# A change to a kernel

A Trainium2 kernel in raw Bass. Each change is traced through the code before it is run; then its result is given, and at the end why.

## The inputs

From the reference program:

~~~python
kernel_name = 'mk_prb_d1_jaxref_r8_0ba156'
~~~

The reference program's inputs, by name, type and shape:

~~~text
L0_attn_X: float32 [2, 1024, 256]
L0_attn_W_in: float32 [256, 768]
L0_attn_b_in: float32 [768]
L0_attn_W_out: float32 [256, 256]
L0_attn_b_out: float32 [256]
L0_attn_gamma: float32 [256]
L0_attn_beta: float32 [256]
L0_ffn_gate_w: float32 [16, 256]
L0_ffn_w_gate: float32 [16, 256, 176]
L0_ffn_w_up: float32 [16, 256, 176]
L0_ffn_w_down: float32 [16, 176, 256]
L0_ffn_sw_gate: float32 [256, 352]
L0_ffn_sw_up: float32 [256, 352]
L0_ffn_sw_down: float32 [352, 256]
~~~

## The kernel

This version passes the check below. Parts that the changes do not touch are left out, as marked.

~~~python
from contextlib import ExitStack
import concourse.bass as bass
from concourse import mybir
P = 128
TOKENS, D, BATCH = 2048, 256, 2
TILES = TOKENS // P
G = 4
GROUPS = TILES // G
TILES_B = TILES // BATCH
DC = D // P
ROT = D // 2
HALF = ROT // 2
E, TOP, CAP = 16, 4, 128
I = 176
I2 = I - P
UP2 = 64
IP = 96
GU = 2 * P + UP2 + I2
VR = D + E
VRK = VR + D
IS = 352
SC = [P, P, IS - 2 * P]
ROW = D + E
SLOT_A, SLOT_B = 8, 16
EPS = 1e-5
WARM_UP = 5
XW = D + 2
INV, RSTD = 0, D + 1
RANK_OFF = 64 - 15 / 32
ROUND = 12582912.0
XG = 6
LOADS = ((0, 2), (2, 4), (4, 8), (8, 12), (12, 16))
ROOTS = ((0, 2), (2, 4), (4, 6), (6, 8), (8, 12), (12, 16))
KEY_STEPS = ((), (), (), (), (), (), (), (0,), (1,), (2,), (3,), (4,), (5,), (6,), (), (7,))
KEYS_IN = 8
CHOSEN, NO_LOGIT = -3e38, 3e38
FILL = (("S", 0, 2), ("D", 0, 0), ("D", 0, 1), ("S", 1, 0), ("S", 1, 1), ("S", 1, 2), ("D", 1, 0), ("D", 1, 1),
        ("S", 2, 0), ("S", 2, 1), None, ("S", 2, 2), ("D", 2, 0), ("D", 2, 1), ("S", 3, 0), ("S", 3, 1),
        ("S", 3, 2), ("D", 3, 0), ("D", 3, 1))
KEYS = ((), (0,), (1, 2), (3, 4), (5,), (6,), (7,), (8, 9), (10, 11), (12,), (13,), (14,), (15,), (), (), ())
SUMS = {9: 0, 14: 1}
M_BANK = (7, 4)
SQUARES = ("", "V4 V5 V6 V7", "K4 K5 K6 K7", "V8 V9 V10", "V11 K8 K9", "K10 K11", "V12 V13 V14", "V15 K12 K13", "K14 K15") + ("",) * 7
WEIGHTS = {1: 0, 3: 1, 6: 2, 9: 3}
MIX_BANK = (2, 3, 5, 1, 2, 3, 5, 1, 4, 0, 2, 3, 5, 1, 4, 0)
F32 = mybir.dt.float32
F32R = mybir.dt.float32r
F16 = mybir.dt.float16
BF16 = mybir.dt.bfloat16
I32 = mybir.dt.int32
U32 = mybir.dt.uint32
ALU = mybir.AluOpType
ACT = mybir.ActivationFunctionType
AX = mybir.AxisListType
C_ID = 0
C_C0 = C_ID + P
C_C2 = C_C0 + P
C_EXP = C_C2 + P
C_ASEL = C_EXP + E
C_TOK = C_ASEL + SLOT_A
C_SPARE = C_TOK + TILES
C_ALL = C_SPARE + 1
H_TRI = 0
H_ONE = H_TRI + P
H_EXP = H_ONE + P
H_IB = H_EXP + E
H_IA = H_IB + SLOT_B * E
H_OFF = H_IA + SLOT_A * E
H_ALL = H_OFF + 1
def layer(nc, x, w_in, bias, b_out, wq_t, w_out, gb, gam_row, bet_row, w_gu, w_dn, sw_gu, sw_last, sw_d, trig, consts, halfs, out):
    ctx = ExitStack()
    with ctx:
        def sb(name, shape, dt=F32):
            return ctx.enter_context(nc.sbuf_tensor(name, shape, dt))
        def sem(name):
            return ctx.enter_context(nc.semaphore(name))
        def sems(name, n):
            return [sem(f"{name}{i}") for i in range(n)]
        rows = nc.dram_tensor("rows", (TOKENS + CAP, ROW), F32, kind="Internal").ap()
        ysum = nc.dram_tensor("ysum", (TOKENS + CAP, D), F32, kind="Internal").ap()
        cst, hst = sb("cst", [P, C_ALL]), sb("hst", [P, H_ALL], F16)
# ... lines 82 to 88 left out
        one_col, expo = sb("one_col", [P, 1]), sb("expo", [P, G, 2])
# ... lines 90 to 100 left out
        xn_all = sb("xn_all", [P, TILES, XW])
        sh = xn_all[:, :, 1:D + 1]
        xt_all = sb("xt_all", [P, TILES, 2, DC, P], F32R)
        vr_all = sb("vr_all", [P, TILES, VR])
        st6, mv, rr, vv, nm = sb("st6", [P, G, 6]), sb("mv", [P, TILES, 2]), sb("rr", [P, TILES]), sb("vv", [P, TILES]), sb("nm", [P, TILES])
        pw, s2 = sb("pw", [P, TILES, 2]), sb("s2", [P, TILES])
        nrm, wprod, wtok = sb("nrm", [P, TILES, 2]), sb("wprod", [P, TILES]), sb("wtok", [P, TILES])
        junk = sb("junk", [P, 4, D], BF16)
        acc = sb("acc", [P, BATCH, 2 * D])
        zero = acc[:, :, :].rearrange("p b n -> p (b n)")[:, 0:ROW]
        cs, acol = sb("cs", [P, BATCH, 4]), sb("acol", [P, BATCH, DC])
        mx, left = sb("mx", [P, TILES, TOP + 8]), sb("left", [P, TILES, E])
        mask16 = sb("mask16", [P, TILES, E], F16)
        ex, em, wd = sb("ex", [P, TILES, E]), sb("em", [P, 2 * G, E]), sb("wd", [P, TILES, E])
        zsum, esum, einv = sb("zsum", [P, TILES]), sb("esum", [P, TILES]), sb("einv", [P, TILES])
        ra, rb = sb("ra", [P, G, E], F16), sb("rb", [P, G, E], F16)
        diag, tb = sb("diag", [P, SLOT_B, E]), sb("tb", [P, SLOT_B])
        spread = sb("spread", [P, SLOT_A, SLOT_B], F16)
        one_junk = sb("one_junk", [P, 1])
        slot_e, idx = sb("slot_e", [P, E]), sb("idx", [P, E], I32)
# ... lines 121 to 144 left out
        bank = [ctx.enter_context(nc.psum_tensor(f"bank{i}", [P, 512], F32)) for i in range(8)]
        def f(ap):
            return ap.bitcast(F32)
# ... lines 148 to 166 left out
            sem(n) for n in ("rank_done", "ra_done", "rb_done", "hot_done", "oat_done", "oat_pool", "table_done"))
        wd_chain, wd_done, tb_chain, spread_done, slot_done, idx_done = (
            sem(n) for n in ("wd_chain", "wd_done", "tb_chain", "spread_done", "slot_done", "idx_done"))
        xt_e, xgt_done, gu_done, silu_done, mid_done, d_done, eo_done, scat_done = (
            sem(n) for n in ("xt_e", "xgt_done", "gu_done", "silu_done", "mid_done", "d_done", "eo_done", "scat_done"))
        sh_done, sg_done, sm_done, hi_m, lo_m, dn_done, kept = (
            sem(n) for n in ("sh_done", "sg_done", "sm_done", "hi_m", "lo_m", "dn_done", "kept"))
        vsq_done, ksq_done, wp_done, w_done, prod_done, tab_done, acc_done = (
            sem(n) for n in ("vsq_done", "ksq_done", "wp_done", "w_done", "prod_done", "tab_done", "acc_done"))
        red_done, cs_done, comb_done, acol_done, aw_done, m_done, m_hi, m_lo = (
            sem(n) for n in ("red_done", "cs_done", "comb_done", "acol_done", "aw_done", "m_done", "m_hi", "m_lo"))
        s2_done, att_done, half_done, ot_pool, ot_dve = (
            sem(n) for n in ("s2_done", "att_done", "half_done", "ot_pool", "ot_dve"))
        y_in, out_sent = sems("y_in", GROUPS), sems("out_sent", 2 * GROUPS)
        x_v = x.rearrange("b (t p) d -> p (b t) d", p=P)
        x_rows = x.rearrange("b s d -> (b s) d")
        out_v = out.rearrange("b (t p) d -> p (b t) d", p=P)
        rows_v = rows.rearrange("(t p) d -> p t d", p=P)
        ysum_v = ysum.rearrange("(t p) d -> p t d", p=P)
        w_v = w_in.rearrange("(c p) n -> p c n", p=P)
        def unit_bank(n):
            return (6, 2)[n % 2] if n <= E else n - 11
        def load_of(t):
            return next(k for k, (a, b) in enumerate(LOADS) if a <= t < b)
        def los_of(t):
            return t + 1 if t < 2 else 2 + t // 2
        block = ctx.enter_context(nc.Block())
        def mm3(dst, lt_hi, lt_lo, r_hi, r_lo, start, stop):
            nc.tensor.matmul(dst, lt_hi, r_hi, start=start, stop=False)
            nc.tensor.matmul(dst, lt_hi, r_lo, start=False, stop=False)
            return nc.tensor.matmul(dst, lt_lo, r_hi, start=False, stop=stop)
        @block.sync
        def _(sp):
            def load_x(k):
                a, b = LOADS[k]
                sp.dma_start(x_all[:, a:b, :], x_v[:, a:b, :]).then_inc(x_in[k], 16)
            def save_xn(g):
                if g == 0:
                    sp.wait_ge(first_done, 2)
                sp.wait_ge(norm_done, G * g + G - 2)
                sp.dma_start(rows_v[:, G * g:G * g + G, 0:D], sh[:, G * g:G * g + G, :]).then_inc(xn_saved, 16)
            def load_expert(e):
                j = e % G
                sp.dma_start(wgu[:, j, :, :], w_gu[e, :, :].rearrange("(c p) n -> p c n", p=P)).then_inc(ew_in[j], 16)
                sp.dma_start(wdn[:, j, 0, :], w_dn[e, 0:P, :]).then_inc(ew_in[j], 16)
                sp.dma_start(wdn[0:I2, j, 1, :], w_dn[e, P:I, :]).then_inc(ew_in[j], 16)
# ... lines 213 to 217 left out
            load_x(3)
            sp.dma_start(cst[:, P:C_ALL], consts[:, P:C_ALL]).then_inc(cst_in, 16)
            sp.dma_start(hst[:, :], halfs).then_inc(cst_in, 16)
            load_x(4)
# ... lines 222 to 252 left out
            for e in range(G, E):
                sp.wait_ge(gu_done, e - G + 1)
                sp.wait_ge(d_done, e - G + 1)
                load_expert(e)
            sp.wait_ge(acc_done, TILES)
            sp.wait_ge(scat_done, 16 * E)
            for g in (2, 3, 0, 1):
                sp.dma_start(yin[:, g * G:(g + 1) * G, :], ysum_v[:, g * G:(g + 1) * G, :]).then_inc(y_in[g], 16)
            for t in range(0, 2 * G, 2):
                if t < G:
                    sp.wait_ge(ot_dve, 2)
                else:
                    sp.wait_ge(ot_pool, t + 2)
# ... lines 266 to 312 left out
            def tokens_half(g):
                pool.wait_ge(hot_done, 2 * g + 1)
                pool.wait_ge(table_done, g - 1)
                for j in (2, 3):
                    t = G * g + j
                    nc.gpsimd.tensor_scalar(oat[:, g % 2, j, :], oa[:, g % 2, j, :], cst[:, C_TOK + t:C_TOK + t + 1], 0.0, ALU.mult, ALU.add).then_inc(oat_pool, 1)
# ... lines 319 to 342 left out
            def query_weights():
                pool.wait_ge(bq_done, 1)
                nc.gpsimd.tensor_tensor(wqt[:, :, :], wqt[:, :, :], gam_b.unsqueeze(1).to_broadcast([P, DC, D]), ALU.mult).then_inc(wq_done, 1)
                pool.wait_ge(wq_done, 1)
                nc.gpsimd.tensor_tensor(wqt[:, :, 1:D], wqt[:, :, 1:D], wqt[:, :, 0:1].to_broadcast([P, DC, D - 1]), ALU.subtract).then_inc(wq_done, 1)
                pool.wait_ge(wq_done, 2)
                pool.wait_ge(bqc_done, 1)
                nc.gpsimd.tensor_copy(wqt[:, :, 0], bqc[:, :]).then_inc(wq_done, 1)
            def gather(e):
                if e >= XG:
                    pool.wait_ge(eo_done, e - XG + 1)
                nc.gpsimd.indirect_dma_start(out=xg[:, e % XG, :], out_offset=None, in_=rows,
                                             in_offset=bass.IndirectOffsetOnAxis(ap=idx[:, e:e + 1], axis=0)).then_inc(gath[e % XG], 16)
            def scatter(e):
                pool.wait_ge(eo_done, e + 1)
                if e:
                    pool.wait_ge(scat_done, 16 * e)
                nc.gpsimd.indirect_dma_start(out=ysum, out_offset=bass.IndirectOffsetOnAxis(ap=idx[:, e:e + 1], axis=0),
                                             in_=eo[:, e % G, :], in_offset=None, compute_op=ALU.add).then_inc(scat_done, 16)
            def weights(k):
                a, b = G * k, G * k + G
                pool.wait_ge(vsq_done, b)
                pool.wait_ge(ksq_done, b)
                nc.gpsimd.tensor_tensor(wprod[:, a:b], nrm[:, a:b, 0], nrm[:, a:b, 1], ALU.mult).then_inc(wp_done, 1)
                pool.wait_ge(wp_done, k + 1)
                nc.gpsimd.tensor_tensor(wtok[:, a:b], wprod[:, a:b], expo[:, :, 1], ALU.pow).then_inc(w_done, 1)
# ... lines 369 to 384 left out
            def add_y(t):
                pool.wait_ge(y_in[t // G], 16)
                nc.gpsimd.tensor_tensor(sh[:, t, :], sh[:, t, :], yin[:, t, :], ALU.add).then_inc(ot_pool, 1)
# ... lines 388 to 394 left out
        def _(act):
# ... lines 396 to 400 left out
            def weights_hi(k, cs_, n, after):
                act.wait_ge(wf_done, after)
                nc.scalar.activation(wkvr_s[:, cs_, 0, n], wf[:, cs_, n], ACT.Copy).then_inc(whi_done, 1)
            def hi_one(t):
                act.wait_ge(t_done, t + 1)
                nc.scalar.activation(xt_all[:, t, 0, :, :], bank[t][:, 0:D].rearrange("p (c n) -> p c n", c=DC), ACT.Copy).then_inc(hi_done, 1)
            def hi_pair(u):
                act.wait_ge(t_done, u + 2)
                nc.scalar.activation(xt_all[:, 2 * u:2 * u + 2, 0, :, :].rearrange("p t c n -> p t (c n)"),
                                     bank[(u + 1) % 2][:, :].rearrange("p (t n) -> p t n", t=2), ACT.Copy).then_inc(hi_done, 1)
            def keep_values(t):
                act.wait_ge(vr_done, t + 1)
                nc.scalar.activation(vr_all[:, t, :], bank[2 + t % 2][:, 0:VR], ACT.Copy).then_inc(v_kept, 1)
            def keep_keys(i):
                act.wait_ge(k_done, i + 1)
                nc.scalar.activation(k_all[:, i, :], bank[4 + i % 2][:, 0:D], ACT.Copy).then_inc(k_kept, 1)
            def tokens_of(g):
                act.wait_ge(hot_done, 2 * g + 1)
                if g >= 2:
                    act.wait_ge(table_done, g - 1)
                for j in range(G if g < 2 else 2):
                    t = G * g + j
                    nc.scalar.activation(oat[:, g % 2, j, :], oa[:, g % 2, j, :], ACT.Copy, scale=cst[:, C_TOK + t:C_TOK + t + 1]).then_inc(oat_done, 1)
            def exps(a, b):
                act.wait_ge(exs_done, b // G)
                nc.scalar.activation(ex[:, a:b, :], ex[:, a:b, :], ACT.Exp).then_inc(exp_done, 1)
            def square(t, keys):
                if t >= 2:
                    act.wait_ge(ksq_done if keys else vsq_done, t - 1)
                if keys:
                    nc.scalar.activation(junk[:, t % 2, :], k_all[:, t, :], ACT.Square, accum_out=nrm[:, t, 0:1]).then_inc(ksq_done, 1)
                else:
                    nc.scalar.activation(junk[:, 2 + t % 2, :], vr_all[:, t, 0:D], ACT.Square, accum_out=nrm[:, t, 1:2]).then_inc(vsq_done, 1)
            def shared_weights_hi(c):
                act.wait_ge(swf_done, c + 1)
                cols = slice(c * P, c * P + SC[c])
                nc.scalar.activation(sw_v[:, :, 0, :, cols], sw[:, :, :, cols], ACT.Copy).then_inc(sw_hi, 1)
# ... lines 438 to 469 left out
            act.wait_ge(table_set, 1)
            nc.scalar.activation(one_junk[:, :], one_col[:, :], ACT.Silu).then_inc(table_set, 1)
            def shared(q, pair):
                g, c = q // 3, q % 3
                n, k = SC[c], q % 2
                if q >= 2:
                    act.wait_ge(sm_done, q - 1)
                act.wait_ge(sh_done, q + 1)
                nc.scalar.activation(sg[0:n, k, :], bank[pair][0:n, :], ACT.Silu).then_inc(sg_done, 1)
            def shared_hi(q):
                g, c = q // 3, q % 3
                n, k = SC[c], q % 2
                act.wait_ge(sm_done, q + 1)
                if g:
                    act.wait_ge(dn_done, 2 * g)
                nc.scalar.activation(smid_s[0:n, c, 0, :], smid[0:n, k, :], ACT.Copy).then_inc(hi_m, 1)
            def evac(e):
                if e >= 2:
                    act.wait_ge(gu_done, e - 1)
                act.wait_ge(xt_e, e + 1)
                nc.scalar.activation(xgt[:, e % 2, :, :], bank[4][:, 0:D].rearrange("p (c n) -> p c n", c=DC), ACT.Copy).then_inc(xgt_done, 1)
            def silu(e):
                k = e % 2
                if e >= 2:
                    act.wait_ge(mid_done, 2 * (e - 1))
                act.wait_ge(gu_done, e + 1)
                nc.scalar.activation(sil[:, k, 0, :], bank[k][:, 0:P], ACT.Silu).then_inc(silu_done, 1)
                nc.scalar.activation(sil[0:I2, k, 1, :], bank[k][0:I2, 2 * P:3 * P], ACT.Silu).then_inc(silu_done, 1)
            def weigh(e):
                j = e % G
                if e >= G:
                    act.wait_ge(scat_done, 16 * (e - G + 1))
                if e == 2:
                    act.wait_ge(bq_done, 1)
                if e == 3:
                    act.wait_ge(wq_done, 1)
                act.wait_ge(d_done, e + 1)
                nc.scalar.activation(eo[:, j, :], bank[5][:, 0:D], ACT.Copy, scale=xg[:, e % XG, D + e:D + e + 1]).then_inc(eo_done, 1)
            def scaled_out(b):
                act.wait_ge(acol_done, 2 * b + 2)
                act.wait_ge(mix_in, 32)
                for c in range(DC):
                    nc.scalar.activation(aw[:, b, c, :], wo[:, c, :], ACT.Copy, scale=acol[:, b, c:c + 1]).then_inc(aw_done, 1)
            def mix_hi(b):
                act.wait_ge(k_done, TILES)
                act.wait_ge(mb_done, b + 1)
                nc.scalar.activation(m_s[:, b, :, 0, :], bank[M_BANK[b]][:, :].rearrange("p (c n) -> p c n", c=DC), ACT.Copy).then_inc(m_hi, 1)
            evac(0)
            shared(0, 0)
# ... lines 519 to 556 left out
        def _(dve):
            def stats(a, b):
# ... lines 559 to 567 left out
                if b == ROOTS[k][1]:
                    a = ROOTS[k][0]
                    dve.wait_ge(ag_done, b)
                    nc.vector.tensor_scalar(pw[:, a:b, 1], mv[:, a:b, 1], EPS, None, ALU.add).then_inc(ve_done, 1)
                    dve.wait_ge(ve_done, k + 1)
                    nc.vector.reciprocal(rr[:, a:b], pw[:, a:b, 1]).then_inc(rr_done, 1)
            def first_tiles():
                a, b = ROOTS[0]
                dve.wait_ge(rr_done, 1)
                nc.vector.tensor_tensor(vv[:, a:b], mv[:, a:b, 1], rr[:, a:b], ALU.mult).then_inc(vv_done, 1)
                dve.wait_ge(vv_done, 1)
                nc.vector.tensor_scalar(pw[:, a:b, 0], vv[:, a:b], EPS, None, ALU.add).then_inc(v2_done, 1)
                dve.wait_ge(pow_done, 1)
                for t in range(a, b):
                    nc.vector.tensor_scalar(sh[:, t, :], x_all[:, t, :], mv[:, t, 0:1], xn_all[:, t, RSTD:RSTD + 1],
                                            ALU.subtract, ALU.mult).then_inc(first_done, 1)
            def lo_one(t):
                dve.wait_ge(hi_done, t + 1)
                nc.vector.tensor_tensor(xt_all[:, t, 1, :, :], bank[t][:, 0:D].rearrange("p (c n) -> p c n", c=DC),
                                        f(xt_all[:, t, 0, :, :]), ALU.subtract).then_inc(lo_done, 1)
            def lo_pair(u):
                dve.wait_ge(hi_done, u + 2)
                pair = slice(2 * u, 2 * u + 2)
                nc.vector.tensor_tensor(xt_all[:, pair, 1, :, :].rearrange("p t c n -> p t (c n)"),
                                        bank[(u + 1) % 2][:, :].rearrange("p (t n) -> p t n", t=2),
                                        f(xt_all[:, pair, 0, :, :]).rearrange("p t c n -> p t (c n)"), ALU.subtract).then_inc(lo_done, 1)
            def largest(t):
                dve.wait_ge(v_kept, t + 1)
                if t == 0:
                    dve.wait_ge(ones_set, 8)
                nc.vector.max(mx[:, t, TOP:TOP + 8], vr_all[:, t, D:VR]).then_inc(mx_done, 1)
                dve.wait_ge(mx_done, t + 1)
                if t == TILES - 1:
                    below_top(GROUPS - 1)
                nc.vector.match_replace(left[:, t, :], mx[:, t, 0:8], vr_all[:, t, D:VR], CHOSEN).then_inc(left_done, 1)
            def below_top(g):
                grp = slice(G * g, G * g + G)
                nc.vector.tensor_tensor(ex[:, grp, :], vr_all[:, grp, D:VR], mx[:, grp, TOP:TOP + 1].to_broadcast([P, G, E]), ALU.subtract).then_inc(exs_done, 1)
            def choose(g):
                grp = slice(G * g, G * g + G)
                if g < GROUPS - 1:
                    below_top(g)
                dve.wait_ge(left_done, G * g + G)
                nc.vector.tensor_tensor(mask16[:, grp, :], left[:, grp, :], vr_all[:, grp, D:VR], ALU.not_equal).then_inc(mask_done, 1)
# ... lines 612 to 644 left out
            def fold(c, cols, row):
                n = cols.stop - cols.start
                nc.vector.scalar_tensor_tensor(wf[:, c, cols], wi[:, c, cols], gam[:, c:c + 1], row[:, 0:n], ALU.mult, ALU.subtract).then_inc(wf_done, 1)
            def shared_fold(c):
                dve.wait_ge(sw_in, 64)
                cols = slice(c * P, c * P + SC[c])
                nc.vector.tensor_tensor(sw[:, :, :, cols], sw[:, :, :, cols], sw_b[:, :, cols].unsqueeze(1).to_broadcast([P, DC, 2, SC[c]]),
                                        ALU.subtract).then_inc(swf_done, 1)
            def shared_rest(c):
                dve.wait_ge(sw_hi, c + 1)
                cols = slice(c * P, c * P + SC[c])
                nc.vector.tensor_tensor(sw_v[:, :, 1, :, cols], sw[:, :, :, cols], f(sw_v[:, :, 0, :, cols]), ALU.subtract).then_inc(sw_lo, 1)
            def down_rest():
                dve.wait_ge(swd_hi, 2)
                nc.vector.tensor_tensor(swd_s[:, 0:2, 1, :], swd[:, :, :], f(swd_s[:, 0:2, 0, :]), ALU.subtract).then_inc(swd_lo, 1)
                nc.vector.tensor_tensor(swd_s[0:SC[2], 2, 1, :], swd_2[0:SC[2], :], f(swd_s[0:SC[2], 2, 0, :]), ALU.subtract).then_inc(swd_lo, 1)
            def query_bias():
                dve.wait_ge(gr_in, 48)
                pq = ph[:, 3, :].rearrange("p (c n) -> p c n", c=DC)
                nc.vector.tensor_tensor(pq, wqt[:, :, :], bet_b.unsqueeze(1).to_broadcast([P, DC, D]), ALU.mult).then_inc(bq_done, 1)
                dve.wait_ge(bq_done, 1)
                nc.vector.tensor_reduce(bqs[:, :], pq, axis=AX.X, op=ALU.add).then_inc(bq_done, 1)
                dve.wait_ge(bq_done, 2)
                nc.vector.tensor_tensor(bqc[:, :], bqs[:, :], bq, ALU.add).then_inc(bqc_done, 1)
# ... lines 669 to 684 left out
            for t in range(TILES):
# ... lines 686 to 698 left out
                if t == 5:
                    stats(14, 16)
                    dve.wait_ge(whi_done, 3)
                    nc.vector.tensor_tensor(wkvr_s[:, :, 1, VR:VRK], wf[:, :, VR:VRK], f(wkvr_s[:, :, 0, VR:VRK]), ALU.subtract).then_inc(klo_done, 1)
                if t == 9:
                    shared_fold(0)
# ... lines 705 to 713 left out
            weights(3 * G, TILES)
            dve.wait_ge(table_done, GROUPS)
            nc.vector.tensor_tensor(diag[:, :, :], bank[6][:, 0:E * SLOT_B].rearrange("p (b e) -> p b e", e=E),
                                    cst[:, C_EXP:C_EXP + E].unsqueeze(1).to_broadcast([P, SLOT_B, E]), ALU.mult).then_inc(tb_chain, 1)
            dve.wait_ge(tb_chain, 1)
            nc.vector.tensor_reduce(tb[:, :], diag[:, :, :], axis=AX.X, op=ALU.add).then_inc(tb_chain, 1)
            dve.wait_ge(tb_chain, 2)
            nc.vector.tensor_tensor(spread[:, :, :], tb[:, :].unsqueeze(1).to_broadcast([P, SLOT_A, SLOT_B]),
                                    cst[:, C_ASEL:C_ASEL + SLOT_A].unsqueeze(2).to_broadcast([P, SLOT_A, SLOT_B]), ALU.mult).then_inc(spread_done, 1)
            dve.wait_ge(slot_done, 1)
            nc.vector.tensor_scalar(slot_e[:, :], bank[6][:, 256:256 + E], 0.0, cst[:, C_SPARE:C_SPARE + 1], ALU.is_equal, ALU.mult).then_inc(tb_chain, 1)
            dve.wait_ge(tb_chain, 3)
            nc.vector.scalar_tensor_tensor(idx[:, :], bank[6][:, 256:256 + E], -1.0, slot_e[:, :], ALU.add, ALU.add).then_inc(idx_done, 1)
            for c in (1, 2):
                shared_fold(c)
# ... lines 729 to 731 left out
            def shared_mid(q, pair):
                n, k = SC[q % 3], q % 2
                if q >= 2:
                    dve.wait_ge(lo_m, q - 1)
                dve.wait_ge(sg_done, q + 1)
                nc.vector.tensor_tensor(smid[0:n, k, :], sg[0:n, k, :], bank[pair + 1][0:n, :], ALU.mult).then_inc(sm_done, 1)
            def shared_lo(q):
                n, k = SC[q % 3], q % 2
                dve.wait_ge(hi_m, q + 1)
                nc.vector.tensor_tensor(smid_s[0:n, q % 3, 1, :], smid[0:n, k, :], f(smid_s[0:n, q % 3, 0, :]), ALU.subtract).then_inc(lo_m, 1)
            def keep(n):
                g, q = FILL[n][1], FILL[n][2]
                dve.wait_ge(xn_saved, 16 * GROUPS)
                dve.wait_ge(dn_done, 2 * g + q + 1)
                pair = slice(g * G + 2 * q, g * G + 2 * q + 2)
                nc.vector.tensor_tensor(sh[:, pair, :], sh[:, pair, :], bank[unit_bank(n)][:, :].rearrange("p (j n) -> p j n", j=2), ALU.add).then_inc(kept, 1)
            def gated(e):
                k = e % 2
                if e >= 2:
                    dve.wait_ge(d_done, e - 1)
                else:
                    dve.wait_ge(tails_set, 3)
                dve.wait_ge(silu_done, 2 * e + 2)
                nc.vector.tensor_tensor(mid[:, k, 0, :], sil[:, k, 0, :], bank[k][:, P:2 * P], ALU.mult).then_inc(mid_done, 1)
                nc.vector.tensor_tensor(mid[0:I2, k, 1, :], sil[0:I2, k, 1, :], bank[k][UP2:UP2 + I2, 2 * P:3 * P], ALU.mult).then_inc(mid_done, 1)
            def products(i):
                j = i % 4
                k_, v_ = k_all[:, i, :], vr_all[:, i, 0:D]
                if i >= 4:
                    dve.wait_ge(acc_done, i - 3)
                v2 = v_[:, 0:ROT].rearrange("p (a n) -> p a n", a=2)[:, ::-1, :]
                nc.vector.tensor_tensor(ph[:, j, D + ROT:2 * D].rearrange("p (a n) -> p a n", a=2),
                                        k_[:, 0:ROT].rearrange("p (a n) -> p a n", a=2), v2, ALU.mult).then_inc(prod_done, 1)
                nc.vector.tensor_tensor(ph[:, j, 0:D], k_, v_, ALU.mult).then_inc(prod_done, 1)
            def rotate(i):
                j = i % 4
                dve.wait_ge(trg_in, 16)
                dve.wait_ge(prod_done, 2 * i + 2)
                pxy = ph[:, j, :].rearrange("p (a n) -> p a n", n=ROT)[:, 0:4:3, :]
                nc.vector.tensor_tensor(ph[:, j, D:2 * D].rearrange("p (a n) -> p a n", a=2), pxy,
                                        trg[:, i % TILES_B, :].rearrange("p (a n) -> p a n", a=2), ALU.mult).then_inc(tab_done, 1)
            def accumulate(i):
                b = i // TILES_B
                if i:
                    dve.wait_ge(acc_done, i)
                dve.wait_ge(tab_done, i + 1)
                dve.wait_ge(w_done, i // G + 1)
                nc.vector.scalar_tensor_tensor(acc[:, b, :], ph[:, i % 4, :], wtok[:, i:i + 1], acc[:, b, :], ALU.mult, ALU.add).then_inc(acc_done, 1)
            def sums(b):
                dve.wait_ge(red_done, b + 1)
                nc.vector.tensor_copy(cs[:, b, :], bank[4][:, 0:4]).then_inc(cs_done, 1)
            def columns(b):
                dve.wait_ge(comb_done, b + 1)
                nc.vector.tensor_scalar(acol[:, b, 0:1], bank[5][:, 4:5], 0.5, None, ALU.add).then_inc(acol_done, 1)
                nc.vector.tensor_scalar(acol[:, b, 1:2], cs[:, b, 1:2], 0.5, 0.5, ALU.mult, ALU.add).then_inc(acol_done, 1)
            def add_bout(b):
                dve.wait_ge(mix_in, 32)
                dve.wait_ge(m_done, b * DC + 2)
                row = bank[M_BANK[b]][0:1, 0:D]
                nc.vector.tensor_tensor(row, row, bout_row[:, :], ALU.add).then_inc(mb_done, 1)
            def mix_lo(b):
                dve.wait_ge(m_hi, b + 1)
                nc.vector.tensor_tensor(m_s[:, b, :, 1, :], bank[M_BANK[b]][:, :].rearrange("p (c n) -> p c n", c=DC), f(m_s[:, b, :, 0, :]),
                                        ALU.subtract).then_inc(m_lo, 1)
            shared_mid(0, 0)
            down_rest()
            shared_lo(0)
            dve.wait_ge(table_done, GROUPS)
            dve.wait_ge(pads_saved, 32)
            dve.wait_ge(zero_set, 2)
            for e in range(E):
                last = FILL[e - 1] if e else ("S", 0, 1)
                q = 3 * last[1] + last[2] if last and last[0] == "S" else None
                if last and q is None:
                    keep(e - 1)
                if e - 1 in SUMS:
                    columns(SUMS[e - 1])
                if q is not None:
                    shared_mid(q, unit_bank(e - 1) if e else 2)
                if q is not None:
                    shared_lo(q)
                gated(e)
                if e == 12:
                    add_bout(0)
                    mix_lo(0)
                if e in SUMS:
                    sums(SUMS[e])
                for i in KEYS[e]:
                    products(i)
                for i in KEYS[e - 1] if e else ():
                    accumulate(i)
                for i in KEYS[e]:
                    rotate(i)
            shared_mid(10, unit_bank(E - 1))
            shared_lo(10)
            shared_mid(11, unit_bank(E))
            add_bout(1)
            nc.vector.reciprocal(s2[:, :], xn_all[:, :, INV]).then_inc(s2_done, 1)
            dve.wait_ge(s2_done, 1)
            def mix(t):
                dve.wait_ge(kept, 2 * (t // G) + 2)
                if t in range(2 * G, 3 * G):
                    dve.wait_ge(ot_pool, t - 2 * G + 1)
                dve.wait_ge(att_done, t + 1)
                nc.vector.scalar_tensor_tensor(sh[:, t, :], bank[MIX_BANK[t]][:, 0:D], s2[:, t:t + 1], sh[:, t, :], ALU.mult, ALU.add).then_inc(half_done, 1)
            def add_y(g):
                grp = slice(g * G, g * G + G)
                dve.wait_ge(y_in[g], 16)
                nc.vector.tensor_tensor(sh[:, grp, :], sh[:, grp, :], yin[:, grp, :], ALU.add).then_inc(ot_dve, 1)
            shared_lo(11)
            mix(0)
            mix_lo(1)
            for t in range(1, 2 * G):
                mix(t)
            add_y(3)
            dve.wait_ge(ot_dve, 1)
            keep(17)
            keep(18)
            mix(2 * G)
            mix(2 * G + 1)
            dve.wait_ge(half_done, G)
            add_y(0)
            for t in range(2 * G + 2, TILES):
                mix(t)
        @block.tensor
        def _(pe):
            pe.wait_ge(warm_set, 1)
            for _ in range(WARM_UP):
                nc.tensor.matmul(bank[0][:, 0:2 * P], warm[:, 0:P], warm, start=True, stop=True)
            def last_row(dst, cols):
                return nc.tensor.matmul(dst, last_gam[:, :], wi[:, 0, cols], start=True, stop=True)
            def last_row_and_bias(k, dst, cols):
                for c in range(DC):
                    nc.tensor.matmul(dst, shift[:, c, :], wi[:, c, cols], start=c == 0, stop=False)
                if k == 0:
                    pe.wait_ge(bias_in, 16)
                nc.tensor.matmul(dst, minus_row[:, :], bin_row[:, k * D:(k + 1) * D], start=False, stop=True).then_inc(sv_done, 1)
            def turn_one(t):
                pe.wait_ge(first_done, t + 1)
                for c in (1, 0):
                    if c == 0:
                        pe.wait_ge(pow_done, 2)
                    last = nc.tensor.transpose(bank[t][:, c * P:(c + 1) * P], xn_all[:, t, c * P:(c + 1) * P], ident)
                last.then_inc(t_done, 1)
            def turn_pair(u):
                pe.wait_ge(norm_done, 2 * u)
                pe.wait_ge(lo_done, 1 if u == 1 else u)
                for j in range(2):
                    for c in range(DC):
                        last = nc.tensor.transpose(bank[(u + 1) % 2][:, (j * DC + c) * P:(j * DC + c + 1) * P], xn_all[:, 2 * u + j, c * P:(c + 1) * P], ident)
                last.then_inc(t_done, 1)
            def values(t):
                pe.wait_ge(lo_done, los_of(t))
                if t >= 2:
                    pe.wait_ge(v_kept, t - 1)
                for k, c in enumerate((1, 0)):
                    if t == 0:
                        pe.wait_ge(wlo_done, k + 1)
                    last = mm3(bank[2 + t % 2][:, 0:VR], xt_all[:, t, 0, c, :], xt_all[:, t, 1, c, :], wkvr_s[:, c, 0, 0:VR], wkvr_s[:, c, 1, 0:VR],
                               c == 1, c == 0)
                last.then_inc(vr_done, 1)
            def keys(i):
                if i == 0:
                    pe.wait_ge(klo_done, 1)
                if i >= 2:
                    pe.wait_ge(k_kept, i - 1)
                for c in range(DC):
                    last = mm3(bank[4 + i % 2][:, 0:D], xt_all[:, i, 0, c, :], xt_all[:, i, 1, c, :], wkvr_s[:, c, 0, VR:VRK], wkvr_s[:, c, 1, VR:VRK],
                               c == 0, c == DC - 1)
                last.then_inc(k_done, 1)
# ... lines 902 to 916 left out
            def table(g):
                pe.wait_ge(hot_done, 2 * g + 2)
                for j in range(G):
                    t = G * g + j
                    if g < 2:
                        pe.wait_ge(oat_done, t + 1)
                    elif j < 2:
                        pe.wait_ge(oat_done, 2 * G + 2 * (g - 2) + j + 1)
                    else:
                        pe.wait_ge(oat_pool, 2 * (g - 2) + j - 1)
                    last = nc.tensor.matmul(bank[6][:, 0:E * SLOT_B], oat[:, g % 2, j, :], ob[:, g % 2, j, :], start=t == 0, stop=t == TILES - 1)
                last.then_inc(table_done, 1)
# ... lines 929 to 932 left out
            last_row(bank[5][:, 0:D], slice(0, D)).then_inc(sv_done, 1)
            nc.tensor.matmul(bank[7][:, 0:E], one_row[:, :], wi[0:1, 0, D:VR], start=True, stop=True).then_inc(sv_done, 1)
            last_row_and_bias(0, bank[6][:, 0:D], slice(0, D))
            pe.wait_ge(id_in, 16)
# ... lines 937 to 953 left out
            def shared_half(q, pair, k):
                g, c = q // 3, q % 3
                n = SC[c]
                for d in range(DC):
                    xr = xt_all[:, g * G:(g + 1) * G, :, d, :]
                    cols = slice(k * IS + c * P, k * IS + c * P + n)
                    last = mm3(bank[pair + k][0:n, :].rearrange("p (t n) -> p t n", n=P), sw_s[:, d, 0, cols], sw_s[:, d, 1, cols],
                               xr[:, :, 0, :], xr[:, :, 1, :], d == 0, d == DC - 1)
                return last
            def shared(q, pair):
                shared_half(q, pair, 0)
                shared_half(q, pair, 1).then_inc(sh_done, 1)
            def shared_down(n):
                g, q = FILL[n][1], FILL[n][2]
                for j in range(2):
                    for c in range(3):
                        m, t = SC[c], 2 * q + j
                        if j == 0 and q == 0:
                            pe.wait_ge(lo_m, g * 3 + c + 1)
                        last = mm3(bank[unit_bank(n)][:, j * D:(j + 1) * D], smid_s[0:m, c, 0, t * P:(t + 1) * P], smid_s[0:m, c, 1, t * P:(t + 1) * P],
                                   swd_s[0:m, c, 0, :], swd_s[0:m, c, 1, :], c == 0, c == 2)
                last.then_inc(dn_done, 1)
            def unit(n):
                if n >= 2 and n <= E and FILL[n - 2]:
                    kind, g, c = FILL[n - 2]
                    if kind == "S":
                        pe.wait_ge(sm_done, 3 * g + c + 1)
                    else:
                        pe.wait_ge(kept, 2 * g + c + 1)
                if FILL[n][0] == "D":
                    shared_down(n)
                elif n != E - 1:
                    shared(3 * FILL[n][1] + FILL[n][2], unit_bank(n))
                else:
                    q = 3 * FILL[n][1] + FILL[n][2]
                    shared_half(q, unit_bank(n), 0)
                    down(E - 1)
                    shared_half(q, unit_bank(n), 1).then_inc(sh_done, 1)
            def turn_rows(e):
                pe.wait_ge(gath[e % XG], 16 * (e // XG + 1))
                if e == 0:
                    pe.wait_ge(k_kept, TILES)
                else:
                    pe.wait_ge(xgt_done, e)
                for c in range(DC):
                    last = nc.tensor.transpose(bank[4][:, c * P:(c + 1) * P], xg[:, e % XG, c * P:(c + 1) * P], ident)
                last.then_inc(xt_e, 1)
            def gate_up(e):
                j, k = e % G, e % 2
                pe.wait_ge(ew_in[j], 48 * (e // G + 1))
                if e >= 2:
                    pe.wait_ge(mid_done, 2 * (e - 1))
                pe.wait_ge(xgt_done, e + 1)
                for q, (lo_, n) in enumerate(((0, P), (P, P), (2 * P, UP2 + I2))):
                    for c in range(DC):
                        last = nc.tensor.matmul(bank[k][0:n, q * P:(q + 1) * P], wgu[:, j, c, lo_:lo_ + n], xgt[:, k, c, :], start=c == 0, stop=c == DC - 1)
                last.then_inc(gu_done, 1)
            def down(e):
                j, k = e % G, e % 2
                pe.wait_ge(mid_done, 2 * e + 2)
                if e == 0:
                    pe.wait_ge(k_kept, TILES)
                else:
                    pe.wait_ge(eo_done, e)
                nc.tensor.matmul(bank[5][:, 0:D], mid[:, k, 0, :], wdn[:, j, 0, :], start=True, stop=False)
                nc.tensor.matmul(bank[5][:, 0:D], mid[0:IP, k, 1, :], wdn[0:IP, j, 1, :], start=False, stop=True).then_inc(d_done, 1)
            def reduce_tokens(b, e):
                pe.wait_ge(acc_done, TILES_B * (b + 1))
                pe.wait_ge(xgt_done, e + 2)
                for q in range(4):
                    last = nc.tensor.matmul(bank[4][:, q:q + 1], acc[:, b, q * P:(q + 1) * P], one_col[:, :], start=True, stop=True)
                last.then_inc(red_done, 1)
            def combine(b, e):
                pe.wait_ge(cs_done, b + 1)
                pe.wait_ge(eo_done, e)
                nc.tensor.matmul(bank[5][:, 4:5], cst[:, C_C0:C_C0 + P], cs[:, b, 0:1], start=True, stop=False)
                nc.tensor.matmul(bank[5][:, 4:5], cst[:, C_C2:C_C2 + P], cs[:, b, 2:3], start=False, stop=False)
                nc.tensor.matmul(bank[5][:, 4:5], cst[:, C_C2:C_C2 + P], cs[:, b, 3:4], start=False, stop=True).then_inc(comb_done, 1)
            def mixing(b, c):
                pe.wait_ge(aw_done, DC * (b + 1))
                pe.wait_ge(wq_done, 3)
                dst = bank[M_BANK[b]][:, c * D:(c + 1) * D]
                for k in range(DC):
                    last = nc.tensor.matmul(dst, wqt[:, k, c * P:(c + 1) * P], aw[:, b, k, :], start=k == 0, stop=k == DC - 1)
                last.then_inc(m_done, 1)
            def mixed(t):
                b, dst = t // TILES_B, bank[MIX_BANK[t]][:, 0:D]
                pe.wait_ge(m_lo, b + 1)
                earlier = [u for u in range(t) if MIX_BANK[u] == MIX_BANK[t]]
                if earlier:
                    pe.wait_ge(half_done, earlier[-1] + 1)
                for d in range(DC):
                    last = mm3(dst, xt_all[:, t, 0, d, :], xt_all[:, t, 1, d, :], m_s[:, b, d, 0, :], m_s[:, b, d, 1, :], d == 0, d == DC - 1)
                last.then_inc(att_done, 1)
# ... lines 1048 to 1056 left out
            pe.wait_ge(spread_done, 1)
            nc.tensor.matmul(bank[6][:, 256:256 + E], spread[:, :, :].rearrange("p a b -> p (a b)"), exp16, start=True, stop=True).then_inc(slot_done, 1)
            keys(KEYS_IN + 6)
            keys(KEYS_IN + 7)
# ... lines 1061 to 1063 left out
            turn_rows(0)
            pe.wait_ge(v_kept, TILES)
            pe.wait_ge(sw_lo, 2)
            shared(1, 2)
            pe.wait_ge(sw_lo, 3)
            for e in range(E):
                if e == 0:
                    pe.wait_ge(sm_done, 1)
                    gate_up(0)
                if e + 1 < E:
                    turn_rows(e + 1)
                if e:
                    gate_up(e)
                if e in SUMS:
                    reduce_tokens(SUMS[e], e)
                if e - 1 in SUMS:
                    pe.wait_ge(acol_done, 2 * SUMS[e - 1] + 2)
                if e:
                    down(e - 1)
                if e == 14:
                    pe.wait_ge(m_lo, 1)
                if e == 0:
                    pe.wait_ge(idx_done, 1)
                if e == 1:
                    pe.wait_ge(sm_done, 2)
                if FILL[e]:
                    unit(e)
                if e in SUMS:
                    combine(SUMS[e], e)
                if e == 11:
                    mixing(0, 0)
                    mixing(0, 1)
            unit(16)
            pe.wait_ge(xgt_done, E)
            mixing(1, 0)
            mixing(1, 1)
            pe.wait_ge(sm_done, 11)
            for t in range(2 * G):
                if t == 2:
                    pe.wait_ge(eo_done, E)
                if t == 3:
                    pe.wait_ge(mid_done, 2 * E)
# ... lines 1106 to 1111 left out
def kernel(L0_attn_X, L0_attn_W_in, L0_attn_b_in, L0_attn_W_out, L0_attn_b_out, L0_attn_gamma, L0_attn_beta,
# ... lines 1113 to 1120 left out
    w_vrk = np.concatenate([w_in[:, v_cols], np.asarray(L0_ffn_gate_w).T, w_in[:, k_cols]], axis=1)
    w_gate, w_up = np.asarray(L0_ffn_w_gate), np.asarray(L0_ffn_w_up)
    gap = np.zeros((E, D, UP2 - I2), np.float32)
    w_gu = np.concatenate([w_gate[:, :, :P], w_up[:, :, :P], w_gate[:, :, P:], gap, w_up[:, :, P:]], axis=2)
    sw = np.concatenate([np.asarray(L0_ffn_sw_gate), np.asarray(L0_ffn_sw_up)], axis=1)
    gamma, beta = np.asarray(L0_attn_gamma)[turned], np.asarray(L0_attn_beta)[turned]
    seq = TOKENS // BATCH
    inv = (1.0 / np.float32(10000.0) ** (np.arange(0, ROT, 2, dtype=np.float32) / np.float32(ROT))).astype(np.float32)
    angle = (np.arange(seq, dtype=np.float32)[:, None] * inv[None, :]).astype(np.float64)
    cos, sin = np.cos(2 * angle) / 4, np.sin(2 * angle) / 4
    trig = np.concatenate([cos, -cos, -sin, -sin], axis=1).astype(np.float32)
    p = np.arange(P)
    same = (p[:, None] % HALF) == (p[None, :] % HALF)
    consts = np.zeros((P, C_ALL), np.float32)
    consts[:, C_ID:C_ID + P] = np.eye(P)
    consts[:, C_C0:C_C0 + P] = 0.25 * same
    consts[:, C_C2:C_C2 + P] = np.where(p[None, :] < HALF, 1.0, -1.0) * same
    consts[:, C_EXP:C_EXP + E] = (p[:, None] % E) == np.arange(E)[None, :]
    consts[:, C_ASEL:C_ASEL + SLOT_A] = (p[:, None] // E) == np.arange(SLOT_A)[None, :]
    consts[:, C_TOK:C_TOK + TILES] = P * np.arange(TILES)[None, :] + p[:, None] + 1
    consts[:, C_SPARE] = TOKENS + 1 + p
    halfs = np.zeros((P, H_ALL), np.float16)
    halfs[:, H_TRI:H_TRI + P] = (p[:, None] < p[None, :]) / 16 - 64 * np.eye(P)
    halfs[:, H_ONE:H_ONE + P] = 1 / 16
    halfs[:, H_EXP:H_EXP + E] = (p[:, None] % E) == np.arange(E)[None, :]
    halfs[:, H_IB:H_IB + SLOT_B * E] = np.repeat(np.arange(SLOT_B) / 16 - 15 / 32, E)[None, :]
# ... lines 1147 to 1158 left out
    for name, a in ins.items():
        a = np.ascontiguousarray(a)
        arrays[f"in_{name}"] = a
        args.append(nc.dram_tensor(f"in_{name}", a.shape, mybir.dt.from_np(a.dtype), kind="ExternalInput").ap())
    args.append(nc.dram_tensor("out", (BATCH, TOKENS // BATCH, D), F32, kind="ExternalOutput").ap())
# ... lines 1164 to 1167 left out
~~~

## The check

Each version is built for the chip and then run in the instruction-level simulator with its race detector on. The run must end, and the outputs must be finite and agree with the reference within bounds. A version can fail by a data race, a semaphore race, a deadlock, NaN or inf, wrong values, a read of memory that it has not written, or a refusal by the build. The simulator fills memory that was never written with NaN and refuses most reads of bytes that still belong to an earlier tile. The race detector takes semaphore waits and drains, with what follows from them, as order. Queue order serves between TensorE's matmuls and transposes, except in the row-tile case below; on another engine it does not order a compute instruction's write after an earlier compute instruction's read, whatever the distance. It also counts as data races, when nothing orders them, two engines on one PSUM bank and 32-partition quadrant, reads included; two matmuls from different row tiles of one tiling mode into one bank and quadrant; and two Pool instructions in which different Q7 cores both read or both write the same 16 partitions, the cores being counted from each operand's start partition. A wait on an engine's compute instruction covers its earlier compute instructions. Most reads of SBUF or PSUM bytes last written under another tensor's name are refused, padding included.

## Change 1, to the kernel above

~~~diff
--- before.py
+++ after.py
@@ -53,9 +53,7 @@
 ACT = mybir.ActivationFunctionType
 AX = mybir.AxisListType
 C_ID = 0
-C_C0 = C_ID + P
-C_C2 = C_C0 + P
-C_EXP = C_C2 + P
+C_EXP = C_ID + P
 C_ASEL = C_EXP + E
 C_TOK = C_ASEL + SLOT_A
 C_SPARE = C_TOK + TILES
@@ -108,7 +106,7 @@
         junk = sb("junk", [P, 4, D], BF16)
         acc = sb("acc", [P, BATCH, 2 * D])
         zero = acc[:, :, :].rearrange("p b n -> p (b n)")[:, 0:ROW]
-        cs, acol = sb("cs", [P, BATCH, 4]), sb("acol", [P, BATCH, DC])
+        pre, acol = sb("pre", [P, BATCH, P]), sb("acol", [P, BATCH, DC])
         mx, left = sb("mx", [P, TILES, TOP + 8]), sb("left", [P, TILES, E])
         mask16 = sb("mask16", [P, TILES, E], F16)
         ex, em, wd = sb("ex", [P, TILES, E]), sb("em", [P, 2 * G, E]), sb("wd", [P, TILES, E])
@@ -173,8 +171,8 @@
             sem(n) for n in ("sh_done", "sg_done", "sm_done", "hi_m", "lo_m", "dn_done", "kept"))
         vsq_done, ksq_done, wp_done, w_done, prod_done, tab_done, acc_done = (
             sem(n) for n in ("vsq_done", "ksq_done", "wp_done", "w_done", "prod_done", "tab_done", "acc_done"))
-        red_done, cs_done, comb_done, acol_done, aw_done, m_done, m_hi, m_lo = (
-            sem(n) for n in ("red_done", "cs_done", "comb_done", "acol_done", "aw_done", "m_done", "m_hi", "m_lo"))
+        pre_done, red_done, acol_done, aw_done, m_done, m_hi, m_lo = (
+            sem(n) for n in ("pre_done", "red_done", "acol_done", "aw_done", "m_done", "m_hi", "m_lo"))
         s2_done, att_done, half_done, ot_pool, ot_dve = (
             sem(n) for n in ("s2_done", "att_done", "half_done", "ot_pool", "ot_dve"))
         y_in, out_sent = sems("y_in", GROUPS), sems("out_sent", 2 * GROUPS)
@@ -506,7 +504,7 @@
                 act.wait_ge(d_done, e + 1)
                 nc.scalar.activation(eo[:, j, :], bank[5][:, 0:D], ACT.Copy, scale=xg[:, e % XG, D + e:D + e + 1]).then_inc(eo_done, 1)
             def scaled_out(b):
-                act.wait_ge(acol_done, 2 * b + 2)
+                act.wait_ge(acol_done, b + 1)
                 act.wait_ge(mix_in, 32)
                 for c in range(DC):
                     nc.scalar.activation(aw[:, b, c, :], wo[:, c, :], ACT.Copy, scale=acol[:, b, c:c + 1]).then_inc(aw_done, 1)
@@ -777,13 +775,18 @@
                 dve.wait_ge(tab_done, i + 1)
                 dve.wait_ge(w_done, i // G + 1)
                 nc.vector.scalar_tensor_tensor(acc[:, b, :], ph[:, i % 4, :], wtok[:, i:i + 1], acc[:, b, :], ALU.mult, ALU.add).then_inc(acc_done, 1)
-            def sums(b):
+            def together(b):
+                half = acc[:, b, :].rearrange("p (q a n) -> p q a n", q=4, a=2)
+                dve.wait_ge(acc_done, TILES_B * (b + 1))
+                nc.vector.tensor_tensor(acc[:, b, 2 * P:3 * P], acc[:, b, 2 * P:3 * P], acc[:, b, 3 * P:4 * P], ALU.add).then_inc(pre_done, 1)
+                dve.wait_ge(pre_done, 4 * b + 1)
+                nc.vector.tensor_tensor(half[:, 0:4:2, 0, :], half[:, 0:4:2, 0, :], half[:, 0:4:2, 1, :], ALU.add).then_inc(pre_done, 1)
+                dve.wait_ge(pre_done, 4 * b + 2)
+                nc.vector.scalar_tensor_tensor(pre[:, b, 0:HALF], half[:, 0, 0, :], 0.5, half[:, 2, 0, :], ALU.mult, ALU.add).then_inc(pre_done, 1)
+                nc.vector.scalar_tensor_tensor(pre[:, b, HALF:P], half[:, 0, 0, :], 0.5, half[:, 2, 0, :], ALU.mult, ALU.subtract).then_inc(pre_done, 1)
+            def columns(b):
                 dve.wait_ge(red_done, b + 1)
-                nc.vector.tensor_copy(cs[:, b, :], bank[4][:, 0:4]).then_inc(cs_done, 1)
-            def columns(b):
-                dve.wait_ge(comb_done, b + 1)
-                nc.vector.tensor_scalar(acol[:, b, 0:1], bank[5][:, 4:5], 0.5, None, ALU.add).then_inc(acol_done, 1)
-                nc.vector.tensor_scalar(acol[:, b, 1:2], cs[:, b, 1:2], 0.5, 0.5, ALU.mult, ALU.add).then_inc(acol_done, 1)
+                nc.vector.tensor_scalar(acol[:, b, :], bank[4][:, 0:DC], 0.5, 0.5, ALU.mult, ALU.add).then_inc(acol_done, 1)
             def add_bout(b):
                 dve.wait_ge(mix_in, 32)
                 dve.wait_ge(m_done, b * DC + 2)
@@ -804,8 +807,6 @@
                 q = 3 * last[1] + last[2] if last and last[0] == "S" else None
                 if last and q is None:
                     keep(e - 1)
-                if e - 1 in SUMS:
-                    columns(SUMS[e - 1])
                 if q is not None:
                     shared_mid(q, unit_bank(e - 1) if e else 2)
                 if q is not None:
@@ -815,13 +816,15 @@
                     add_bout(0)
                     mix_lo(0)
                 if e in SUMS:
-                    sums(SUMS[e])
+                    columns(SUMS[e])
                 for i in KEYS[e]:
                     products(i)
                 for i in KEYS[e - 1] if e else ():
                     accumulate(i)
                 for i in KEYS[e]:
                     rotate(i)
+                if e + 1 in SUMS:
+                    together(SUMS[e + 1])
             shared_mid(10, unit_bank(E - 1))
             shared_lo(10)
             shared_mid(11, unit_bank(E))
@@ -843,14 +846,14 @@
             mix_lo(1)
             for t in range(1, 2 * G):
                 mix(t)
-            add_y(3)
-            dve.wait_ge(ot_dve, 1)
             keep(17)
             keep(18)
             mix(2 * G)
+            add_y(3)
             mix(2 * G + 1)
             dve.wait_ge(half_done, G)
             add_y(0)
+            dve.wait_ge(ot_dve, 1)
             for t in range(2 * G + 2, TILES):
                 mix(t)
         @block.tensor
@@ -1018,17 +1021,10 @@
                 nc.tensor.matmul(bank[5][:, 0:D], mid[:, k, 0, :], wdn[:, j, 0, :], start=True, stop=False)
                 nc.tensor.matmul(bank[5][:, 0:D], mid[0:IP, k, 1, :], wdn[0:IP, j, 1, :], start=False, stop=True).then_inc(d_done, 1)
             def reduce_tokens(b, e):
-                pe.wait_ge(acc_done, TILES_B * (b + 1))
+                pe.wait_ge(pre_done, 4 * b + 4)
                 pe.wait_ge(xgt_done, e + 2)
-                for q in range(4):
-                    last = nc.tensor.matmul(bank[4][:, q:q + 1], acc[:, b, q * P:(q + 1) * P], one_col[:, :], start=True, stop=True)
-                last.then_inc(red_done, 1)
-            def combine(b, e):
-                pe.wait_ge(cs_done, b + 1)
-                pe.wait_ge(eo_done, e)
-                nc.tensor.matmul(bank[5][:, 4:5], cst[:, C_C0:C_C0 + P], cs[:, b, 0:1], start=True, stop=False)
-                nc.tensor.matmul(bank[5][:, 4:5], cst[:, C_C2:C_C2 + P], cs[:, b, 2:3], start=False, stop=False)
-                nc.tensor.matmul(bank[5][:, 4:5], cst[:, C_C2:C_C2 + P], cs[:, b, 3:4], start=False, stop=True).then_inc(comb_done, 1)
+                nc.tensor.matmul(bank[4][:, 0:1], pre[:, b, :], one_col[:, :], start=True, stop=True)
+                nc.tensor.matmul(bank[4][:, 1:2], acc[:, b, P:2 * P], one_col[:, :], start=True, stop=True).then_inc(red_done, 1)
             def mixing(b, c):
                 pe.wait_ge(aw_done, DC * (b + 1))
                 pe.wait_ge(wq_done, 3)
@@ -1070,14 +1066,14 @@
                 if e == 0:
                     pe.wait_ge(sm_done, 1)
                     gate_up(0)
+                if e - 1 in SUMS:
+                    pe.wait_ge(acol_done, SUMS[e - 1] + 1)
                 if e + 1 < E:
                     turn_rows(e + 1)
                 if e:
                     gate_up(e)
                 if e in SUMS:
                     reduce_tokens(SUMS[e], e)
-                if e - 1 in SUMS:
-                    pe.wait_ge(acol_done, 2 * SUMS[e - 1] + 2)
                 if e:
                     down(e - 1)
                 if e == 14:
@@ -1088,8 +1084,6 @@
                     pe.wait_ge(sm_done, 2)
                 if FILL[e]:
                     unit(e)
-                if e in SUMS:
-                    combine(SUMS[e], e)
                 if e == 11:
                     mixing(0, 0)
                     mixing(0, 1)
@@ -1127,14 +1121,11 @@
     seq = TOKENS // BATCH
     inv = (1.0 / np.float32(10000.0) ** (np.arange(0, ROT, 2, dtype=np.float32) / np.float32(ROT))).astype(np.float32)
     angle = (np.arange(seq, dtype=np.float32)[:, None] * inv[None, :]).astype(np.float64)
-    cos, sin = np.cos(2 * angle) / 4, np.sin(2 * angle) / 4
+    cos, sin = np.cos(2 * angle) / 2, np.sin(2 * angle) / 2
     trig = np.concatenate([cos, -cos, -sin, -sin], axis=1).astype(np.float32)
     p = np.arange(P)
-    same = (p[:, None] % HALF) == (p[None, :] % HALF)
     consts = np.zeros((P, C_ALL), np.float32)
     consts[:, C_ID:C_ID + P] = np.eye(P)
-    consts[:, C_C0:C_C0 + P] = 0.25 * same
-    consts[:, C_C2:C_C2 + P] = np.where(p[None, :] < HALF, 1.0, -1.0) * same
     consts[:, C_EXP:C_EXP + E] = (p[:, None] % E) == np.arange(E)[None, :]
     consts[:, C_ASEL:C_ASEL + SLOT_A] = (p[:, None] // E) == np.arange(SLOT_A)[None, :]
     consts[:, C_TOK:C_TOK + TILES] = P * np.arange(TILES)[None, :] + p[:, None] + 1
~~~

### Trace

1. The hunks, in order.
 - Constants: `C_C0` and `C_C2` go, `C_EXP = C_ID + P`.
 - `cs` [P,2,4] becomes `pre` [P,2,128].
 - Semaphores `cs_done` and `comb_done` go, `pre_done` comes.
 - ACT `scaled_out` waits `acol_done >= b + 1`.
 - DVE `sums` becomes `together` (in place on `acc`, into `pre`); `columns` reads `bank[4][:, 0:DC]`.
 - DVE loop: `columns` runs at e = 9 and 14, `together` at the end of e = 8 and 13.
 - DVE tail: `add_y(3)` moves behind `keep(17)`, `keep(18)`, `mix(8)`; the `ot_dve` wait moves behind `add_y(0)`.
 - PE: `reduce_tokens` has two matmuls, `combine` goes, the `acol_done` wait moves before `turn_rows`.
 - Host: cos and sin are halved instead of quartered; two constant blocks go.

2. Constants. `consts` is built with `C_ALL` columns and loaded by `cst[:, P:C_ALL]`, so `C_EXP` = 128 is written by the same DMA before its use. No printed use of the removed offsets remains.

3. Is the algebra the same? The chunks of `acc` are q0 = kv[0:128], q1 = kv[128:256], q2 = kv times [cos, -cos], q3 = swapped product times [-sin, -sin].
 - Old column 0 was 0.5 + 0.25(q0 lo + hi) ± (q2 + q3, lo + hi), with tables divided by 4.
 - New: q2 += q3, then lo += hi for q0 and q2, then `pre` = 0.5·h0 ± h2, and finally 0.5·sum + 0.5. That gives 0.25·h0 ± 0.5·h2, with tables divided by 2: equal.
 - `ALU.mult, ALU.subtract` gives 0.5·h0 − h2, the minus sign `C_C2` had for columns ≥ 64.
 - Column 1 is 0.5·q1 + 0.5, and q1 is untouched.

4. Are the steps inside `together` ordered?
 - By the end of e = 8, `accumulate` has run for 0..9 (`KEYS[7]` is (8, 9)); the wait is `acc_done >= 8`. Tiles 8 and 9 write `acc[:, 1]`. At e = 13, tile 15 has just been issued and the wait is 16.
 - The first add takes `pre_done` to 1 and the second waits 1; the next pair waits 2 and takes it to 4. For b = 1 the values are 5, 6, 7, 8, with waits 5 and 6.
 - Every read after write inside has its wait. The last two write disjoint halves of `pre`. Only DVE increments the semaphore.
 - `zero` overlaps `acc`, but `dve.wait_ge(pads_saved, 32)` precedes the loop.

5. PE and bank 4. At e = 9, `turn_rows(10)` fills bank 4, and `xgt_done >= 11` says that ACT has evacuated it.
 - `pre_done >= 4` covers `pre`, and through DVE's earlier instructions `acc[:, 0, P:2P]`.
 - Two matmuls write columns 0 and 1, each with `start=True`. The Trainium skill's PSUM page says that such a start clears bits and not data, so column 0 survives.
 - `columns` waits `red_done >= 1` and reads [P,2] into `acol`. At e = 10, `pe.wait_ge(acol_done, SUMS[e - 1] + 1)` now stands before `turn_rows(11)`, so the DVE read is over before bank 4 is rewritten.
 - At e = 15 there is no `turn_rows(16)`; `mixing(1, …)` writes bank 4 only behind the wait for 2.

6. Waits lost with `combine`: `cs_done` and `eo_done >= e`. Bank 5 now has no DVE reader in the loop, and `down` keeps `pe.wait_ge(eo_done, e)` against `weigh`. Bank 5 closes.

7. Can the loop lock up?
 - PE at e = 9 needs the end of DVE e = 8: `keep(7)` (unit 7, earlier), `gated(8)` (gate_up 8, earlier), and accumulates of tiles 8 and 9, which already stood there.
 - PE at e = 10 needs DVE `gated(9)` and `columns(0)`, which rest on gate_up 9 and the reduction at e = 9.
 - The order of `evac` and `silu` in ACT's loop is left out. No cycle follows from printed lines.
 - `scaled_out` finds 1, then 2, sooner than before.

8. The tail. The old order was `add_y(3)`, `dve.wait_ge(ot_dve, 1)`, `keep(17)`, `keep(18)`: the wait put the add on `sh[:, 12:16]` before the keeps. The new order is `keep(17)`, `keep(18)`, `mix(8)`, `add_y(3)`.
 - `FILL[17]` is ("D", 3, 0), so `keep(17)` reads and writes `sh[:, 12:14]`. `FILL[18]` is ("D", 3, 1), so `keep(18)` reads and writes `sh[:, 14:16]`.
 - `add_y(3)` reads and writes `sh[:, 12:16]`. Does anything order it after the keeps?

9. The count of `kept`: eight D units in `FILL`. Groups 0 to 2 bring it to 6, `keep(17)` to 7, `keep(18)` to 8.
 - `add_y` waits only `y_in[3] >= 16`. That DMA rests on `acc_done` and `scat_done`, and neither depends on `kept`.
 - `mix(8)` waits `kept >= 2 * (8 // 4) + 2` = 6, met before the two keeps finish. Its `ot_pool >= 1` concerns tile 8 of group 2. Its `att_done >= 9` comes from `mixed(8)` in bank 4, whose printed waits are `m_lo` and `half_done`.
 - The wait for 8 comes only in `mix(12)`, after `add_y(3)`. The moved `ot_dve` wait also comes after it.

10. Does one instruction between help? The VectorE page of the Trainium skill reports that one intervening DVE op removed the stale read measured there. Here `keep(18)` also reads the bytes that `add_y(3)` writes, and the check does not accept queue order on DVE for a write after an earlier read, whatever the distance. `mix(8)` brings no wait for 7 or 8, so the pair is unordered.

11. Could an unprinted line close it? Some Pool lines after `add_y(t)` and PE lines after `mid_done, 2 * E` are left out. A `kept` wait of 8 there, ahead of tile 8, would reach DVE through `ot_pool` or `att_done`; tile 8 needs only 6. No printed line supplies it.

12. The other moved pair: `add_y(3)` before `mix(12)` is covered by `ot_dve >= 1`, first met by `add_y(3)` itself. `add_y(0)` keeps its `half_done >= 4`, and output still waits `ot_dve >= 2`.

13. Weighing. The new reduction is consistent in values, banks and semaphores. The one fault found is `add_y(3)` against `keep(17)` and `keep(18)` on `sh[:, 12:16]`, unordered by any printed wait on every schedule. The forecast is a data race.

Verdict before the run: it fails with a data race (chance of passing: 10 in 100).

### Result

The version failed with a data race.

~~~text
RaceCondition: Single-core race (core 0)
READ(xn_all) without proper synchronization with prior op WRITE(xn_all) which is DVE instruction #299, but this READ is only synchronized with DVE instructions through #294.
Prior Instruction I-1564 : DVE TensorTensor wait:S[dn_done]>=7 out=[dt.float32@xn_all_set+3097:[[4128, 128], [258, 2], [1, 256]]] in=[dt.float32@xn_all_set+3097:[[4128, 128], [258, 2], [1, 256]], dt.float32@bank6_set:[[512, 128], [1, 512]]] op=AluOpType.add  update:S[kept]++1
Current Instruction I-1573 : DVE TensorTensor wait:S[y_in3]>=16 out=[dt.float32@xn_all_set+3097:[[4128, 128], [258, 4], [1, 256]]] in=[dt.float32@xn_all_set+3097:[[4128, 128], [258, 4], [1, 256]], dt.float32@x_all_set+3072:[[4096, 128], [1, 1024]]] op=AluOpType.add  update:S[ot_dve]++1
~~~

## Trying a fix

Steps 8 to 10 found this. I-1573 is `add_y(3)`, waiting only `y_in3` >= 16; I-1564, `dn_done` >= 7, is `keep(17)`, DVE #299, with synchronization only through #294. The repair waits for `kept` at 8, covering both keeps, directly before `add_y(3)`.

~~~diff
--- before.py
+++ after.py
@@ -850,4 +850,5 @@
             keep(18)
             mix(2 * G)
+            dve.wait_ge(kept, 2 * GROUPS)
             add_y(3)
             mix(2 * G + 1)
~~~

The eight D units raise `kept` to 8, and `keep(17)` and `keep(18)` stand earlier in the same queue, so the wait orders both before `add_y(3)` and cannot block itself. `mix(12)` still waits `ot_dve` >= 1, and both increments of that semaphore come from DVE in order. The remaining risk is a second fault hidden by the first, likely on the output or Pool side, where lines are left out. A pass is expected. Chance of passing: 88 in 100.

The patched version passed the check.

The run confirms the order: the message is gone and no second fault shows. The patched version was not run on a chip. The wait cures the fault, because the count of 8 holds `add_y(3)` until both keeps have finished. It gives up only the overlap of `add_y(3)` with their tail and keeps the move and the new reduction.

## Why change 1 failed

The deciding rule is the check's: issue order on DVE orders neither a read nor a write after an earlier write, so a wait or a drain, or what follows from one, must. Before the change `dve.wait_ge(ot_dve, 1)` stood between `add_y(3)` and the keeps and held them in the opposite order.

The VectorE page of the Trainium skill says that the DRAIN does not make a same-engine read-after-write safe, but reports that one intervening DVE op removed the stale read it measured. Here `mix(8)` intervenes, so harm on a chip is unclear.

The trace in hindsight. The forecast was right, by the right cause. Steps 8 and 9 decided it.

One clause of step 9 is false: `acc_done` and `scat_done` do depend on `kept`, since the PE waits `kept` in `unit` before later `gate_up` and `down` calls, up to `kept` >= 6 in `unit(15)` ahead of `down(15)`. That is short of 7 and 8, so the conclusion stands. Step 9 also lists `half_done` for `mixed(8)`, but bank 4 has no earlier tile in `MIX_BANK`, so that call makes no such wait.

Step 11 left a doubt about unprinted lines, and step 7 one about ACT's loop order. The message settles the first: no unprinted wait had brought DVE past #294. The patched version adds one wait and keeps everything else, so the new reduction, bank 4 and the ACT order held in its run. The message does not name the pair with `keep(18)`; it is the same fault, and the wait for 8 covers it too.

To carry over. When an access is moved past another access of the same bytes on an engine other than TensorE, and at least one of them writes, check that a semaphore wait or a drain, directly or through another engine, orders them in the new direction; the old wait only ordered the old direction.
